# A change to a kernel

A Trainium2 kernel in raw Bass. Each change is traced through the code before it is run; then its result is given, and at the end why.

## The inputs

From the reference program:

~~~python
kernel_name = 'mk_sandwich_d1_jaxref_r8_140a74'
~~~

The reference program's inputs, by name, type and shape:

~~~text
L0_attn_x: float32 [2, 1024, 128]
L0_attn_wq: float32 [128, 1024]
L0_attn_wk_down: float32 [128, 64]
L0_attn_wv_down: float32 [128, 64]
L0_attn_wk_up: float32 [32, 128]
L0_attn_wv_up: float32 [32, 128]
L0_attn_wo: float32 [1024, 128]
L0_ffn_gate_weight: float32 [32, 128]
L0_ffn_gate_bias: float32 [32]
L0_ffn_w_gate: float32 [32, 128, 64]
L0_ffn_w_up: float32 [32, 128, 64]
L0_ffn_w_down: float32 [32, 64, 128]
L0_ffn_shared_w_gate: float32 [128, 64]
L0_ffn_shared_w_up: float32 [128, 64]
L0_ffn_shared_w_down: float32 [64, 128]
L0_ffn_anchor_w_gate: float32 [16, 128, 32]
L0_ffn_anchor_w_up: float32 [16, 128, 32]
L0_ffn_anchor_w_down: float32 [16, 32, 128]
~~~

## The kernel

This version passes the check below. Parts that the changes do not touch are left out, as marked.

~~~python
from contextlib import ExitStack
import concourse.bass as bass
from concourse import mybir
ACT = mybir.ActivationFunctionType
ALU = mybir.AluOpType
AX = mybir.AxisListType
F32 = mybir.dt.float32
F32R = mybir.dt.float32r
BF16 = mybir.dt.bfloat16
U32 = mybir.dt.uint32
P = 128
B, T, D = 2, 1024, 128
HEADS, GROUPS, HD, LAT = 8, 2, 128, 32
REP = HEADS // GROUPS
CH = 512
TPC = CH // P
CPB = T // CH
NCH = B * CPB
NT = B * T // P
SCALE = HD ** -0.5
EPS = 1e-5
QROWS = 3 * LAT
SHIFTS = 2
KROWS = QROWS + SHIFTS
MASK = -1e30
E, EI = 32, 64
L, LI = 16, 32
SI = 64
EG, ETOP, GTOP = 4, 6, 2
EPG = E // EG
ET, LT = E * EI // P, L * LI // P
MT = ET + LT + 1
SHARED = MT - 1
EQ, LQ = EI // ET, LI // LT
NU = NCH * MT
WROWS = 3 * E + L
ROUTED_SCALE, ANCHOR_ALPHA = 0.2, 0.1
BIG = 3.0e38
SENTINEL = 3.2e38
CHUNKS = [(b, c if b == 0 else CPB - 1 - c) for b in range(B) for c in range(CPB)]
CHUNK = [CPB * b + c for b, c in CHUNKS]
BLOCKS = [(b, c, g) for b, c in CHUNKS for g in range(GROUPS)]
NB = len(BLOCKS)
BANKS = 6
KTBUF = 4
QRING = 3
HRING = 3
WSPLITS = range(0, MT, 3)
ROUTE_COST = (30, 30, 120, 19, 44, 23, 23, 22, 20, 48, 29, 50, 180, 59, 52, 49, 42, 18, 29, 27, 29, 27, 29, 27)
ROUTE_STEPS = len(ROUTE_COST)
ROUTED = {k: n for n, k in enumerate(k for k in range(NU) if k % MT != SHARED)}
def kts(n):
    return TPC * (BLOCKS[n][1] + 1)
def first_col(n, kt):
    return P * max(0, kt - TPC * BLOCKS[n][1])
def pack(cols):
    return 4 if cols == P else 2 if cols == 2 * P else 1
def p1_steps(n):
    c = BLOCKS[n][1]
    out = []
    for i in range(TPC) if n else reversed(range(TPC)):
        own = pack(P * (i + 1))
        out += [("p1", n, i, j, 0, 1) for j in range(REP) if c]
        out += [("p1", n, i, j, c, own) for j in range(0, REP, own)]
    return out
def p1_cols(ev):
    _, n, i, j, h, wide = ev
    return CH if h < BLOCKS[n][1] else P * (i + 1)
def p2_steps(n):
    return [("p2", n, kt, j, w) for kt in range(kts(n)) for w in [pack(CH - first_col(n, kt))] for j in range(0, REP, w)]
WARM = 14
LATE = 82
PACE = 0.5
HOP = 10
PE_DEPTH = 17
DMA_TRIP = 200
class Order:
    def __init__(self):
        self.steps = {}
        self.bank = {}
        self.before = {}
    def step(self, engine, ev, cost, rank, *after, bank=0, until=None):
        assert ev not in self.steps, ev
        self.steps[ev] = (engine, cost, rank, [a for a in after if a], bank, until)
    def settle(self):
        steps = self.steps
        left = {ev: len(set(s[3])) for ev, s in steps.items()}
        next_of = {}
        for ev, s in steps.items():
# ... lines 90 to 95 left out
        for ev in steps:
            if not left[ev]:
                ready[steps[ev][0]].append(ev)
        def banks_at(width):
            opens = []
            for b in range(0, BANKS, width):
                at = 0
                for u in users[b:b + width]:
                    gone = steps[u][5] if u else None
                    at = max(at, 0 if u is None else end[gone] + HOP if gone in end else 1 << 60)
                mate = users[b ^ 1]
                opens.append((at, width == 1 and (mate is None or steps[mate][5] in end), b))
            return opens
# ... lines 109 to 142 left out
def plan():
    o = Order()
    step = o.step
    def chunk_of(n):
        b, c, _ = BLOCKS[n]
        return CPB * b + c
# ... lines 149 to 178 left out
        rank = 1.85 if g else 0.7
# ... lines 180 to 183 left out
        rank = 0.75 + 0.02 * j
# ... lines 185 to 189 left out
        rank = 2.2 if c == 1 else c + 1.5
# ... lines 191 to 203 left out
    for n in range(NB):
        b, c, g = BLOCKS[n]
        m = chunk_of(n)
        rank = n + 0.2 if n > 1 else 1.2
        if n:
            step("PE", ("proj", n), 70, rank, ("xT_lo", m), ("a_lo",), bank=1, until=("q_lo", n))
            step("ACT", ("q_hi", n), 60, rank, ("proj", n), n >= 2 and ("q_dma", n - 1))
            step("DVE", ("q_lo", n), 69, rank, ("q_hi", n), n >= 2 and ("q_dma", n - 1))
            step("SP", ("q_dma", n), 180, rank, ("q_lo", n), n >= QRING and p2_steps(n - QRING)[-1])
        ks = [("k_dma", CPB * b + cc) if CPB * b + cc else ("k0_lo", g) for cc in range(c + 1)]
        vs = [("v_copy", CPB * b + cc) for cc in range(c + 1)]
        steps = p1_steps(n)
        for x, ev in enumerate(steps):
            rank = n + 0.9 * x / len(steps) + 0.9
            _, _, i, j, h, wide = ev
            cols = p1_cols(ev)
            peak = ("max", *ev[1:])
            qs = [("q_dma", n)] if n else [("q0_lo", jj) for jj in range(j, j + wide)]
            step("PE", ev, wide * max(19, cols * 23 // CH) + 16 * (h == c), rank, *qs, *ks, ("consts",), bank=1, until=peak)
            step("DVE", peak, 15 + wide * cols * 104 // 1000, rank, ev, n >= 2 and ("nm_split", n - 2))
        step("DVE", ("nm_split", n), 45, n + 1, *[("max", *ev[1:]) for ev in steps], n >= 1 and ("shift", n - 1))
        step("PE", ("shift", n), 60, n + 1, ("nm_split", n), bank=1, until=("shift_copy", n))
        step("ACT", ("shift_copy", n), 60, n + 1, ("shift", n), n >= 2 and ("s_dma", n - 2))
        step("SP", ("s_dma", n), 60, n + 1, ("shift_copy", n))
        steps = p2_steps(n)
        for x, ev in enumerate(steps):
            _, _, kt, j, w = ev
            rank = n + 2 + x / len(steps)
            cols = CH - first_col(n, kt)
            diag = kt >= TPC * c
            step("PE", ev, max(19, cols * w * 23 // CH) + 16 * diag, rank, ("s_dma", n), b and ("unit_rows",), bank=1, until=("exp", *ev[1:]))
            old = KT[n, kt] - KTBUF
            done = None
            if old >= 0:
                on, okt = KT_AT[old]
                done = ("ones", on, okt) if okt % 2 == 0 else ("add", on, okt, 1)
            step("ACT", ("exp", *ev[1:]), 22 + w * cols * 80 // 1000, rank, ev, old >= 0 and ("pv", *KT_AT[old]), done)
            if j + w == REP:
                exps = [("exp", *e[1:]) for e in steps if e[2] == kt]
                step("PE", ("pv", n, kt), 10 + cols * 17 // 100, rank - 0.2, *exps, *vs,
                     kt == 0 and n >= 1 and ("yl", n - 1))
                if kt % 2:
                    for half in range(2):
                        step("POOL", ("add", n, kt, half), 2 * (8 + cols * 252 // 1000), rank - 0.1, ("pv", n, kt - 1),
                             *[e for e in exps if e[3] // 2 <= half])
                    step("PE", ("ones", n, kt - 1), 10 + (CH - first_col(n, kt - 1)) * 17 // 100, rank - 0.2, ("add", n, kt, 0), ("add", n, kt, 1),
                     kt == 1 and n >= 1 and ("recip", n - 1))
        step("DVE", ("recip", n), 170, n + 2, ("ones", n, kts(n) - 2))
        step("DVE", ("yl", n), 70, n + 2, ("recip", n), ("pv", n, kts(n) - 1), n >= GROUPS and ("post_out", n // GROUPS - 1))
    for m in range(NCH):
        rank = GROUPS * m + 3.6
        prior = m >= 1
        step("PE", ("post_out", m), 190, rank, ("yl", GROUPS * m + 1), ("yl", GROUPS * m), bank=1, until=("post_nrm", m))
        step("DVE", ("post_mom", m), 126, rank, ("post_out", m))
        step("POOL", ("post_rstd", m), 170, rank, ("post_mom", m))
        step("ACT", ("post_nrm", m), 165, rank, ("post_rstd", m), prior and ("post_T", m - 1))
        step("POOL", ("post_add", m), 129, rank, ("post_nrm", m))
        if m:
            rank = LATE + MT * m
        pace = PACE if m else 0
# ... lines 264 to 275 left out
        step("ACT", ("cwT_copy", m), 45, rank + pace * ROUTE_STEPS, ("post_cwT", m), prior and ("cwb", 0, m - 1), prior and ("cwb", 1, m - 1))
        for part in range(2):
            step("PE", ("cwb", part, m), 50, rank + pace * ROUTE_STEPS, ("cwT_copy", m), bank=1, until=("cwb_copy", part, m))
            step("ACT", ("cwb_copy", part, m), 60, rank + pace * ROUTE_STEPS, ("cwb", part, m),
                 m >= 2 and ("mul", MT * (m - 1) - 2))
    step("POOL", ("tables",), 600, 2.5, ("xn_rstd", 0))
    for a in range(3):
        step("SP", ("load", a), 200, 2, ("am2",) if a == 0 else ("wsplit", a - 1, WSPLITS[-1]))
        for t in WSPLITS:
            step("POOL", ("wsplit", a, t), 210, 3 + 2 * a + t / MT, ("wsplit", a, t - 3) if t else ("load", a), ("k_dma", NCH - 1) if a == 2 and t == 0 else None)
    last_exp = ("exp", *p2_steps(NB - 1)[-1][1:])
    for k in range(NU):
        m, t = divmod(k, MT)
        rank = 100 + k
        need = [("post_T_lo", m)] + ([("wsplit", 2, WSPLITS[-1]), last_exp] if k == 0 else [])
        if t != SHARED:
            step("PE", ("g", k), 68, rank, *need, k >= 1 and (("g", k - 1) if (k - 1) % MT != SHARED else ("u", k - 1)), bank=1, until=("silu", k))
            step("ACT", ("silu", k), 60, rank, ("g", k), k >= HRING and ("h", k - HRING), k == 0 and ("ones", NB - 1, kts(NB - 1) - 2))
            step("POOL", ("mul", k), 130, rank, ("silu", k), *([("cwb_copy", 0, m), ("cwb_copy", 1, m)] if t == 0 else []))
            step("PE", ("u", k), 68, rank + 0.5, ("g", k), bank=1, until=("lo", k))
            step("DVE", ("h", k), 69, rank - 1, ("mul", k), ("u", k))
        else:
            step("PE", ("u", k), 68, rank, *need, ("g", k - 1), bank=1, until=("lo", k))
            step("ACT", ("silu", k), 60, rank, ("u", k), k >= HRING and ("h", k - HRING))
            step("DVE", ("h", k), 69, rank - 1, ("silu", k), ("u", k))
        step("ACT", ("hi", k), 60, rank - 2, ("h", k), k >= HRING and ("down", k - HRING))
        step("DVE", ("lo", k), 69, rank - 2, ("hi", k))
        step("PE", ("down", k), 68, rank - 3, ("lo", k), k >= 1 and ("down", k - 1), k == 0 and ("yl", NB - 1), t == 0 and m >= 1 and ("fin_copy", m - 1))
    for m in range(NCH):
        rank = 100 + MT * m + MT + 1
        step("ACT", ("fin_copy", m), 60, 0, ("down", MT * m + MT - 1), m >= 1 and ("fin_T", m - 1))
        step("PE", ("fin_T", m), 110, rank, ("fin_copy", m), bank=1, until=("fin_nrm", m))
        step("DVE", ("fin_mom", m), 126, rank, ("fin_T", m))
        step("POOL", ("fin_rstd", m), 170, rank, ("fin_mom", m))
# ... lines 310 to 313 left out
KT_AT = [(n, kt) for n in range(NB) for kt in range(kts(n))]
KT = {at: k for k, at in enumerate(KT_AT)}
PLACED, PLAN = plan()
BANK, BEFORE = PLACED.bank, PLACED.before
def count(engine, *kinds):
    return {ev: k + 1 for k, ev in enumerate(e for e in PLAN[engine] if e[0] in kinds)}
MISC = count("PE", "xT", "k0", "q0", "kproj", "vproj", "proj", "am", "am2", "shift", "post_out", "post_T", "post_logits", "post_cwT", "cwb", "fin_T")
SCORES = count("PE", "p1", "p2")
PV = count("PE", "pv")
ONES = count("PE", "ones")
G = count("PE", "g")
U = count("PE", "u")
DOWN = count("PE", "down")
HI = count("ACT", "xT_hi", "a3_hi", "a_hi", "k0_hi", "q0_hi", "k_hi", "q_hi", "post_T_hi")
NORMED = count("ACT", "xn_nrm", "post_nrm", "post_nrm2", "fin_nrm")
COPIED = count("ACT", "m_copy", "v_copy", "shift_copy", "cwT_copy", "cwb_copy", "post_tanh", "fin_copy")
EXP = count("ACT", "exp")
SILU = count("ACT", "silu")
H_HI = count("ACT", "hi")
LO = count("DVE", "xT_lo", "a3_lo", "a_lo", "k0_lo", "q0_lo", "k_lo", "q_lo", "post_T_lo")
MAX = count("DVE", "max")
MOM = count("DVE", "xn_mom", "post_mom", "post_mom2", "fin_mom")
H = count("DVE", "h")
H_LO = count("DVE", "lo")
RSTD = count("POOL", "xn_rstd", "post_rstd", "post_rstd2", "fin_rstd")
ADD = count("POOL", "add")
MUL = count("POOL", "mul")
WSPLIT = count("POOL", "wsplit")
LN = {ev: k for k, ev in enumerate(MOM)}
MOM_OF = {"xn_rstd": "xn_mom", "post_rstd": "post_mom", "post_rstd2": "post_mom2", "fin_rstd": "fin_mom",
          "xn_nrm": "xn_mom", "post_nrm": "post_mom", "post_nrm2": "post_mom2", "fin_nrm": "fin_mom"}
RSTD_OF = {"xn_nrm": "xn_rstd", "post_nrm": "post_rstd", "post_nrm2": "post_rstd2", "fin_nrm": "fin_rstd"}
def q_landed(n):
    return 16 * 3 * (n // QRING + (n % QRING > 0))
def build(nc, x, wq, small, wo, gate_bias, w_gate, w_up, w_down,
          shared_w_gate, shared_w_up, shared_w_down, anchor_w_gate, anchor_w_up, anchor_w_down, out):
    with ExitStack() as ctx:
        def sb(name, shape, dt=F32):
            return ctx.enter_context(nc.sbuf_tensor(name, shape, dt))
        def sem(name):
            return ctx.enter_context(nc.semaphore(name))
# ... lines 355 to 357 left out
        kst = sb("kst", [P, GROUPS, B * T], F32R)
        qst = sb("qst", [P, QRING, REP, CH], F32R)
# ... lines 360 to 365 left out
        with nc.sbuf_tensor("k_hi", [GROUPS * LAT, CH], F32R) as k_hi, nc.sbuf_tensor("k_lo", [GROUPS * LAT, CH], F32R) as k_lo:
# ... lines 367 to 378 left out
        ident_bf = sb("ident_bf", [P, P], BF16)
        mask1 = sb("mask1", [P, P], BF16)
        mask2 = sb("mask2", [P, P], BF16)
        ones = sb("ones", [P, LAT])
# ... lines 383 to 386 left out
        half = sb("half", [P, 1])
# ... lines 388 to 408 left out
        rank = sb("rank", [P, TPC, EG])
# ... lines 410 to 421 left out
        with nc.sbuf_tensor("probs", [P, KTBUF, REP, CH], F32) as probs, nc.sbuf_tensor("raw", [P, MT * P], F32) as raw:
            pass
        silu = sb("silu", [P, HRING, CH])
# ... lines 425 to 434 left out
        ps = ctx.enter_context(nc.psum_tensor("ps", [P, BANKS, CH], F32))
        acc = ctx.enter_context(nc.psum_tensor("acc", [P, CH], F32))
        total = ctx.enter_context(nc.psum_tensor("total", [P, CH], F32))
        def bank(ev):
            return ps[:, BANK[ev], :]
        def tiles(ap):
            return ap.rearrange("p (t d) -> p t d", d=D)
        def normed_of(ev):
            return normed_x if ev[0] in ("xn_nrm", "fin_nrm") else normed_p
        def rows_of(c):
            return x_sb[:, TPC * c:TPC * c + TPC, :]
        def cols_of(c):
            return slice(CH * c, CH * c + CH)
# ... lines 448 to 472 left out
        unit_rows = sem("unit_rows")
# ... lines 474 to 482 left out
        exp_ready = sem("exp_ready")
# ... lines 484 to 490 left out
        g_full = sem("g_full")
        u_full = sem("u_full")
        silu_ready = sem("silu_ready")
# ... lines 494 to 504 left out
        def _(sp):
            def load_inner(experts, anchors, *shared):
                sp.dma_start(w_raw[:, 0:ET, :], experts.rearrange("p (t c) -> p t c", c=P)).then_inc(gu_w_in, 16)
                sp.dma_start(w_raw[:, ET:ET + LT, :], anchors.rearrange("p (t c) -> p t c", c=P)).then_inc(gu_w_in, 16)
                for r, part in enumerate(shared):
                    sp.dma_start(w_raw[:, SHARED, SI * r:SI * r + SI], part).then_inc(gu_w_in, 16)
            for ev in PLAN["SP"]:
                kind = ev[0]
# ... lines 513 to 518 left out
                elif kind == "load":
                    a = ev[1]
                    if a == 0:
                        sp.wait_ge(misc_full, max(MISC["am",], MISC["am2",]))
                        load_inner(w_gate, anchor_w_gate, shared_w_up, shared_w_gate)
                    elif a == 1:
# ... lines 525 to 531 left out
                elif kind == "k_dma":
                    c = ev[1]
                    sp.wait_ge(lo_ready, LO["k_lo", c])
                    for r, part in enumerate((k_hi, k_lo, k_hi)):
                        sp.dma_start(kst[LAT * r:LAT * r + LAT, :, cols_of(c)].bitcast(F32), part[:].bitcast(F32)).then_inc(k_in[c], 16)
                elif kind == "q_dma":
                    n = ev[1]
                    sp.wait_ge(lo_ready, LO["q_lo", n])
                    if n >= QRING:
                        sp.wait_ge(scores_full, SCORES[p2_steps(n - QRING)[-1]])
                    for r, part in enumerate((q_hi, q_hi, q_lo)):
                        sp.dma_start(qst[LAT * r:LAT * r + LAT, n % QRING, :, :].bitcast(F32), part[:].bitcast(F32)).then_inc(q_in[n % QRING], 16)
                elif kind == "s_dma":
                    n = ev[1]
                    sp.wait_ge(copied, COPIED["shift_copy", n])
                    if n >= QRING:
                        sp.wait_ge(scores_full, SCORES[p2_steps(n - QRING)[-1]])
                    sp.dma_start(qst[QROWS:KROWS, n % QRING, :, :].bitcast(F32), shift_rows[:, n % 2, :].bitcast(F32)).then_inc(shift_in[n % QRING], 16)
                elif kind == "store":
                    m = ev[1]
# ... lines 552 to 555 left out
        def _(pool):
            links = [0]
            def link(ins):
                links[0] += 1
                ins.then_inc(pool_link, 1)
                pool.wait_ge(pool_link, links[0])
            link(nc.gpsimd.memset(ident[:], 0.0))
            nc.gpsimd.affine_select(out=ident[:], in_=ident[:], compare_op=ALU.not_equal, fill=1.0, base=0,
                                    pattern=[[-1, P]], channel_multiplier=1).then_inc(identity, 1)
            pool.wait_ge(filled, 2)
            for ev in PLAN["POOL"]:
                kind = ev[0]
                if ev == ("xn_rstd", 0):
                    k = LN["xn_mom", 0]
                    pool.wait_ge(var0_ready, 1)
                    nc.gpsimd.tensor_tensor(rstd[:, k], var_eps[:, k], half[:].to_broadcast([P, TPC]), ALU.pow).then_inc(rstd_ready, 1)
                elif kind == "wk3":
                    pool.wait_ge(small_in, 16)
                    wk = wkv[:, 0:GROUPS * LAT].rearrange("p (l g) -> p g l", g=GROUPS)
                    for g in range(GROUPS):
# ... lines 576 to 581 left out
                elif kind in ("xn_rstd", "post_rstd", "post_rstd2", "fin_rstd"):
                    mom = (MOM_OF[kind], ev[1])
                    k = LN[mom]
                    pool.wait_ge(mom_ready, MOM[mom])
                    nc.gpsimd.tensor_scalar(neg_mean[:, k], mv[:, k, :, 0], -1.0, None, ALU.mult)
                    link(nc.gpsimd.tensor_scalar(var_eps[:, k], mv[:, k, :, 1], EPS, None, ALU.add))
# ... lines 588 to 599 left out
                elif kind == "tables":
# ... lines 601 to 606 left out
                    nc.gpsimd.affine_select(out=v, in_=v, compare_op=ALU.not_equal, fill=1.0, base=-3 * E,
                                            pattern=[[-1, L], [0, LQ]], channel_multiplier=1).then_inc(tables, 1)
                    nc.gpsimd.iota(anchor_lo[:], pattern=[[E // L, L]], base=0, channel_multiplier=0,
                                   allow_small_or_imprecise_dtypes=True).then_inc(tables, 1)
                    link(nc.gpsimd.memset(lower[:], 0.0))
                    nc.gpsimd.affine_select(out=lower[:], in_=lower[:], compare_op=ALU.is_ge, fill=1.0, base=0,
                                            pattern=[[-1, EG], [1, EG]], channel_multiplier=0).then_inc(tables, 1)
                    nc.gpsimd.memset(cand[:, :, E:E + 2], SENTINEL).then_inc(tables, 1)
                elif kind == "add":
                    _, n, kt, part = ev
                    k = KT[n, kt]
                    js = slice(2 * part, 2 * part + 2)
                    cols = slice(first_col(n, kt), CH)
                    into = probs[:, (k - 1) % KTBUF, js, cols]
                    pool.wait_ge(pv_done, PV["pv", n, kt - 1])
                    pool.wait_ge(exp_ready, max(EXP["exp", *e[1:]] for e in p2_steps(n) if e[2] == kt and e[3] // 2 <= part))
                    nc.gpsimd.tensor_tensor(into, into, probs[:, k % KTBUF, js, cols], ALU.add).then_inc(added, 1)
                elif kind == "post_add":
                    m = ev[1]
                    pool.wait_ge(normed_ready, NORMED["post_nrm", m])
                    nc.gpsimd.tensor_tensor(rows_of(CHUNK[m]), rows_of(CHUNK[m]), normed_p[:], ALU.add).then_inc(resid_ready, 1)
                elif kind == "fin_add":
                    m = ev[1]
                    pool.wait_ge(normed_ready, NORMED["fin_nrm", m])
                    nc.gpsimd.tensor_tensor(rows_of(CHUNK[m]), rows_of(CHUNK[m]), normed_x[:], ALU.add).then_inc(y_ready, 1)
                elif kind == "wsplit":
                    _, a, t = ev
                    ts = slice(t, min(MT if a == 0 else SHARED, t + 3))
                    if t == 0 and a == 0:
                        pool.wait_ge(gu_w_in, 16 * 4)
                    elif t == 0 and a == 1:
                        pool.wait_ge(gu_w_in, 16 * 6)
                    elif t == 0:
                        pool.wait_ge(down_w_in, 16 * 3)
                        pool.wait_ge(k_in[NCH - 1], 16 * 3)
                    if a < 2:
                        link(nc.gpsimd.tensor_copy(w_hi[:, a, ts, :], w_raw[:, ts, :]))
# ... lines 644 to 650 left out
                elif kind == "mul":
                    k = ev[1]
                    m, t = divmod(k, MT)
                    pool.wait_ge(silu_ready, SILU["silu", k])
                    if t == 0:
                        pool.wait_ge(copied, max(COPIED["cwb_copy", part, m] for part in range(2)))
                    nc.gpsimd.tensor_tensor(silu[:, k % HRING, :], silu[:, k % HRING, :], cwb[:, m % 2, t // ET, :], ALU.mult).then_inc(scaled_ready, 1)
        @block.scalar
        def _(act):
            for ev in PLAN["ACT"]:
# ... lines 661 to 673 left out
                elif kind == "k0_hi":
                    g = ev[1]
                    act.wait_ge(misc_full, MISC["k0", g])
                    nc.scalar.activation(kst[0:QROWS, g, cols_of(0)], bank(("k0", g))[0:QROWS], ACT.Copy).then_inc(hi_ready, 1)
                elif kind == "q0_hi":
                    j = ev[1]
                    act.wait_ge(misc_full, MISC["q0", j])
                    nc.scalar.activation(qst[0:QROWS, 0, j, :], bank(("q0", j))[0:QROWS], ACT.Copy).then_inc(hi_ready, 1)
                elif ev == ("xn_nrm", 0):
                    k = LN["xn_mom", 0]
# ... lines 684 to 708 left out
                elif kind in ("xT_hi", "post_T_hi"):
                    c = ev[1] if kind == "xT_hi" else CHUNK[ev[1]]
                    full = (kind[:-3], ev[1])
                    act.wait_ge(misc_full, MISC[full])
                    if kind == "post_T_hi":
                        act.wait_ge(misc_full, max(MISC["proj", GROUPS * ev[1] + 1], MISC["vproj", c], MISC["kproj", c] if c else MISC["k0", GROUPS - 1]))
                    nc.scalar.activation(xT_hi[:, cols_of(c)], bank(full), ACT.Copy).then_inc(hi_ready, 1)
                elif kind == "k_hi":
                    c = ev[1]
# ... lines 718 to 721 left out
                elif kind == "q_hi":
                    n = ev[1]
                    act.wait_ge(misc_full, MISC["proj", n])
                    if n >= 2:
                        act.wait_ge(q_in[(n - 1) % QRING], q_landed(n - 1))
                    nc.scalar.activation(q_hi[:], bank(("proj", n)), ACT.Copy).then_inc(hi_ready, 1)
                elif kind == "m_copy":
                    act.wait_ge(misc_full, MISC["am2",])
                    nc.scalar.activation(m_sb[:].rearrange("p g d -> p (g d)"), bank(("am2",))[:, 0:GROUPS * D], ACT.Copy).then_inc(copied, 1)
                elif kind == "v_copy":
                    c = ev[1]
                    act.wait_ge(misc_full, MISC["vproj", c])
                    nc.scalar.activation(v_sb[:, TPC * c:TPC * c + TPC, :].rearrange("p t l -> p (t l)"),
                                         bank(("vproj", c))[:, 0:TPC * GROUPS * LAT], ACT.Copy).then_inc(copied, 1)
                elif kind == "shift_copy":
                    n = ev[1]
                    act.wait_ge(misc_full, MISC["shift", n])
                    if n >= 2:
                        act.wait_ge(shift_in[(n - 2) % QRING], 16 * ((n - 2) // QRING + 1))
                    nc.scalar.activation(shift_rows[:, n % 2, :], bank(("shift", n))[0:SHIFTS * REP], ACT.Copy).then_inc(copied, 1)
                elif kind == "exp":
                    _, n, kt, j, w = ev
                    k = KT[n, kt]
                    full = ("p2", *ev[1:])
                    cols = CH - first_col(n, kt)
                    act.wait_ge(scores_full, SCORES[full])
                    if k >= KTBUF:
                        on, okt = KT_AT[k - KTBUF]
                        act.wait_ge(pv_done, PV["pv", on, okt])
                        if okt % 2:
                            act.wait_ge(added, ADD["add", on, okt, 1])
                        else:
                            act.wait_ge(ones_done, ONES["ones", on, okt])
                    nc.scalar.activation(probs[:, k % KTBUF, j:j + w, CH - cols:CH], bank(full)[:, 0:w * cols].rearrange("p (w c) -> p w c", w=w), ACT.Exp).then_inc(exp_ready, 1)
                elif kind == "post_tanh":
                    m = ev[1]
                    act.wait_ge(misc_full, MISC["post_logits", m])
                    if m >= 1:
                        act.wait_ge(route_done, ROUTE_STEPS * (m - 1) + 1)
                    nc.scalar.activation(enx[:].rearrange("p t e -> p (t e)"), bank(("post_logits", m))[:, 0:TPC * E], ACT.Tanh, scale=0.5).then_inc(copied, 1)
                elif kind == "cwT_copy":
                    m = ev[1]
                    act.wait_ge(misc_full, MISC["post_cwT", m])
                    if m >= 1:
                        act.wait_ge(misc_full, max(MISC["cwb", part, m - 1] for part in range(2)))
                    nc.scalar.activation(cwT[:], bank(("post_cwT", m)).bitcast(BF16)[0:WROWS, 0:CH], ACT.Copy).then_inc(copied, 1)
                elif kind == "cwb_copy":
                    _, part, m = ev
                    act.wait_ge(misc_full, MISC["cwb", part, m])
                    if m >= 2:
                        act.wait_ge(scaled_ready, MUL["mul", MT * (m - 1) - 2])
                    nc.scalar.activation(cwb[:, m % 2, part, :], bank(("cwb", part, m)), ACT.Copy, scale=(1.0, ANCHOR_ALPHA)[part]).then_inc(copied, 1)
                elif kind == "silu":
                    k = ev[1]
# ... lines 776 to 778 left out
                    if k >= HRING:
                        act.wait_ge(h_ready, H["h", k - HRING])
                    if k in ROUTED:
                        act.wait_ge(g_full, G["g", k])
                        nc.scalar.activation(silu[:, k % HRING, :], bank(("g", k)), ACT.Silu).then_inc(silu_ready, 1)
                    else:
                        act.wait_ge(u_full, U["u", k])
                        nc.scalar.activation(silu[0:SI, k % HRING, :], bank(("u", k))[SI:P], ACT.Silu).then_inc(silu_ready, 1)
                elif kind == "hi":
                    k = ev[1]
                    rows = P if k in ROUTED else SI
                    act.wait_ge(h_ready, H["h", k])
                    if k >= HRING:
                        act.wait_ge(down_done, DOWN["down", k - HRING])
                    nc.scalar.activation(h_hi[0:rows, k % HRING, :], bank(("u", k))[0:rows], ACT.Copy).then_inc(h_hi_ready, 1)
                elif kind == "fin_copy":
                    m = ev[1]
# ... lines 796 to 800 left out
        def _(dve):
            links = [0]
            def link(ins):
                links[0] += 1
                ins.then_inc(vec_link, 1)
                dve.wait_ge(vec_link, links[0])
            def moments(ev, src):
                k = LN[ev]
                if MOM[ev] > 1:
                    dve.wait_ge(mom_ready, MOM[ev] - 1)
                for t in range(TPC):
                    last = nc.vector.bn_stats(stats[:, t, :], src[:, t, :])
                link(last)
                for t in range(TPC):
                    last = nc.vector.bn_aggr(mv[:, k, t, :], stats[:, t, :])
                last.then_inc(mom_ready, 1)
            def halves(dst_hi, dst_lo, src):
                link(nc.vector.tensor_copy(dst_hi, src))
                return nc.vector.tensor_tensor(dst_lo, src, dst_hi.bitcast(F32), ALU.subtract)
            nc.vector.memset(half[:], -0.5).then_inc(filled, 1)
            nc.vector.memset(ones[:], 1.0).then_inc(filled, 1)
            nc.vector.memset(kst[QROWS:KROWS, :, 0:T].bitcast(F32), 1.0).then_inc(unit_rows, 1)
            for ev in PLAN["DVE"]:
                kind = ev[0]
# ... lines 825 to 831 left out
                elif kind == "unit_rows":
                    nc.vector.memset(kst[QROWS:KROWS, :, T:].bitcast(F32), 1.0).then_inc(unit_rows, 1)
                elif kind == "wkv_split":
                    dve.wait_ge(small_in, 16)
# ... lines 836 to 880 left out
                elif kind == "max":
                    _, n, i, j, h, w = ev
                    full = ("p1", *ev[1:])
                    keys = p1_cols(full)
                    dve.wait_ge(scores_full, SCORES[full])
                    nc.vector.tensor_reduce(nmax_h[:, n % 2, i, j:j + w, h], bank(full)[:, 0:w * keys].rearrange("p (w k) -> p w k", w=w),
                                            AX.X, ALU.max, negate=True).then_inc(max_ready, 1)
                elif kind == "nm_split":
                    n = ev[1]
                    dve.wait_ge(max_ready, max(MAX["max", *e[1:]] for e in p1_steps(n)))
                    left = nmax_h[:, n % 2, :, :, 0]
                    if BLOCKS[n][1]:
# ... lines 893 to 898 left out
                elif kind == "recip":
                    n = ev[1]
                    dve.wait_ge(ones_done, ONES["ones", n, kts(n) - 2])
                    link(nc.vector.transpose(rb[:], total[:]))
                    link(nc.vector.reciprocal(inverse[:], rb[:].rearrange("p (q l) -> p q l", l=LAT)[:, :, 0]))
                    nc.vector.transpose(rb[:].rearrange("p (q l) -> p q l", l=LAT), inverse[:].unsqueeze(2).to_broadcast([P, CH // LAT, LAT])).then_inc(recip_ready, 1)
                elif kind == "yl":
                    n = ev[1]
                    dve.wait_ge(recip_ready, n + 1)
                    dve.wait_ge(pv_done, PV["pv", n, kts(n) - 1])
                    if n >= GROUPS:
                        dve.wait_ge(misc_full, MISC["post_out", n // GROUPS - 1])
                    nc.vector.tensor_tensor(ylat[:, BLOCKS[n][2], :], acc[:], rb[:], ALU.mult).then_inc(ylat_ready, 1)
                elif kind == "post_mom":
                    dve.wait_ge(misc_full, MISC["post_out", ev[1]])
# ... lines 914 to 991 left out
                elif kind == "h":
# ... lines 993 to 997 left out
                    else:
                        dve.wait_ge(silu_ready, SILU["silu", k])
                    up = bank(("u", k))[0:rows]
                    nc.vector.tensor_tensor(up, silu[0:rows, k % HRING, :], up, ALU.mult).then_inc(h_ready, 1)
                elif kind == "lo":
                    k = ev[1]
                    rows = P if k in ROUTED else SI
                    dve.wait_ge(h_hi_ready, H_HI["hi", k])
                    nc.vector.tensor_tensor(h_lo[0:rows, k % HRING, :], bank(("u", k))[0:rows], h_hi[0:rows, k % HRING, :].bitcast(F32), ALU.subtract).then_inc(h_lo_ready, 1)
        @block.tensor
        def _(pe):
            def bank_turn(ev):
                for user in BEFORE[ev]:
                    kind = user[0]
                    if kind == "p1":
                        pe.wait_ge(max_ready, MAX["max", *user[1:]])
                    elif kind == "p2":
                        pe.wait_ge(exp_ready, EXP["exp", *user[1:]])
                    elif kind in ("xT", "post_T"):
                        pe.wait_ge(lo_ready, LO[kind + "_lo", user[1]])
                    elif kind == "kproj":
                        pe.wait_ge(lo_ready, LO["k_lo", user[1]])
                    elif kind == "proj":
                        pe.wait_ge(lo_ready, LO["q_lo", user[1]])
                    elif kind == "am":
                        pe.wait_ge(lo_ready, LO["a_lo",])
                    elif kind in ("k0", "q0"):
                        pe.wait_ge(lo_ready, LO[kind + "_lo", user[1]])
                    elif kind == "am2":
                        pe.wait_ge(copied, COPIED["m_copy",])
                    elif kind == "vproj":
                        pe.wait_ge(copied, COPIED["v_copy", user[1]])
                    elif kind == "shift":
                        pe.wait_ge(copied, COPIED["shift_copy", user[1]])
                    elif kind == "post_logits":
                        pe.wait_ge(copied, COPIED["post_tanh", user[1]])
                    elif kind == "post_cwT":
                        pe.wait_ge(copied, COPIED["cwT_copy", user[1]])
                    elif kind == "cwb":
                        pe.wait_ge(copied, COPIED["cwb_copy", *user[1:]])
                    elif kind == "post_out":
                        pe.wait_ge(normed_ready, NORMED["post_nrm", user[1]])
                    elif kind == "fin_T":
                        pe.wait_ge(normed_ready, NORMED["fin_nrm", user[1]])
                    elif kind == "g":
                        pe.wait_ge(silu_ready, SILU["silu", user[1]])
                    else:
                        pe.wait_ge(h_lo_ready, H_LO["lo", user[1]])
            def three(dst, lhs, rhs):
                nc.tensor.matmul(dst, lhs[0], rhs[0], start=True, stop=False)
                nc.tensor.matmul(dst, lhs[0], rhs[1], start=False, stop=False)
                return nc.tensor.matmul(dst, lhs[1], rhs[0], start=False, stop=True)
            pe.wait_ge(identity, 1)
            pe.wait_ge(filled, 2)
            for ev in PLAN["PE"]:
# ... lines 1053 to 1056 left out
                elif kind == "k0":
# ... lines 1058 to 1061 left out
                    own = slice(QROWS * g, QROWS * g + QROWS)
                    three(bank(ev)[0:QROWS], (wk3_hi[:, own], wk3_lo[:, own]), (xT_hi[:, cols_of(0)], xT_lo[:, cols_of(0)])).then_inc(misc_full, 1)
                elif kind == "q0":
                    j = ev[1]
                    pe.wait_ge(lo_ready, max(LO["a3_lo",], LO["xT_lo", 0]))
                    bank_turn(ev)
                    own = slice(QROWS * j, QROWS * j + QROWS)
                    three(bank(ev)[0:QROWS], (a3_hi[:, own], a3_lo[:, own]), (xT_hi[:, cols_of(0)], xT_lo[:, cols_of(0)])).then_inc(misc_full, 1)
                elif kind == "am":
                    pe.wait_ge(up_scaled, 1)
# ... lines 1072 to 1109 left out
                elif kind == "proj":
# ... lines 1111 to 1113 left out
                    heads = slice(REP * LAT * g, REP * LAT * (g + 1))
                    pe.wait_ge(lo_ready, max(LO["a_lo",], LO["xT_lo", m]))
                    bank_turn(ev)
                    three(bank(ev), (a_hi[:, heads], a_lo[:, heads]), (xT_hi[:, cols_of(m)], xT_lo[:, cols_of(m)])).then_inc(misc_full, 1)
                elif kind == "p1":
                    _, n, i, j, h, w = ev
                    b, c, g = BLOCKS[n]
                    if n:
                        pe.wait_ge(q_in[n % QRING], q_landed(n))
                    else:
                        pe.wait_ge(lo_ready, max(LO["q0_lo", jj] for jj in range(j, j + w)))
                    for kc in range(CPB * b, CPB * b + c + 1):
                        if kc:
# ... lines 1127 to 1130 left out
                    bank_turn(ev)
                    at = T * b + CH * h
                    keys = p1_cols(ev)
                    s = bank(ev)[:, 0:w * keys].rearrange("p (w k) -> p w k", w=w)
                    for r in range(w):
                        last = nc.tensor.matmul(s[:, r, :], qst[0:QROWS, n % QRING, j + r, P * i:P * i + P], kst[0:QROWS, g, at:at + keys],
                                                start=(r == 0), stop=(h < c))
                    if h == c:
                        last = nc.tensor.matmul(s[:, :, P * i:P * i + P], ident_bf[:], mask1[:].unsqueeze(1).to_broadcast([P, w, P]), start=False, stop=True)
                    last.then_inc(scores_full, 1)
                elif kind == "shift":
                    n = ev[1]
                    pe.wait_ge(nm2_ready, n + 1)
                    bank_turn(ev)
                    for i in range(TPC):
                        last = nc.tensor.transpose(bank(ev)[0:SHIFTS * REP, P * i:P * i + P], nm2[:, i].rearrange("p a j -> p (a j)").bitcast(F32), ident[:])
                    last.then_inc(misc_full, 1)
                elif kind == "p2":
                    _, n, kt, j, w = ev
                    b, c, g = BLOCKS[n]
                    diag = kt >= TPC * c
                    cols = CH - first_col(n, kt)
                    pe.wait_ge(shift_in[n % QRING], 16 * (n // QRING + 1))
                    pe.wait_ge(unit_rows, b + 1)
                    bank_turn(ev)
                    at = T * b + P * kt
                    s = bank(ev)[:, 0:w * cols].rearrange("p (w c) -> p w c", w=w)
                    last = nc.tensor.matmul(s, kst[0:KROWS, g, at:at + P], qst[0:KROWS, n % QRING, j:j + w, CH - cols:CH], start=True, stop=not diag)
                    if diag:
                        last = nc.tensor.matmul(s[:, :, 0:P], ident_bf[:], mask2[:].unsqueeze(1).to_broadcast([P, w, P]), start=False, stop=True)
                    last.then_inc(scores_full, 1)
                elif kind == "pv":
                    _, n, kt = ev
                    b, c, g = BLOCKS[n]
                    cols = slice(first_col(n, kt), CH)
                    pe.wait_ge(exp_ready, max(EXP["exp", *e[1:]] for e in p2_steps(n) if e[2] == kt))
                    if kt == 0:
                        if n >= 1:
                            pe.wait_ge(ylat_ready, n)
                        pe.wait_ge(copied, max(COPIED["v_copy", CPB * b + cc] for cc in range(c + 1)))
                    for j in range(REP):
                        last = nc.tensor.matmul(acc[LAT * j:LAT * j + LAT, cols], v_sb[:, (T // P) * b + kt, LAT * g:LAT * g + LAT], probs[:, KT[n, kt] % KTBUF, j, cols],
                                                start=(kt == 0), stop=(kt == kts(n) - 1))
                    last.then_inc(pv_done, 1)
                elif kind == "ones":
                    _, n, kt = ev
                    cols = slice(first_col(n, kt), CH)
                    pe.wait_ge(added, max(ADD["add", n, kt + 1, part] for part in range(2)))
                    if kt == 0 and n >= 1:
                        pe.wait_ge(recip_ready, n)
# ... lines 1181 to 1209 left out
                elif kind == "cwb":
# ... lines 1211 to 1213 left out
                    bank_turn(ev)
                    nc.tensor.matmul(bank(ev), sel[:, part, :], cwT[:], start=True, stop=True).then_inc(misc_full, 1)
                elif kind == "g":
                    k = ev[1]
# ... lines 1218 to 1223 left out
                    bank_turn(ev)
                    three(bank(ev), (w_hi[:, 0, t, :], w_lo[:, 0, t, :]), (xT_hi[:, cols], xT_lo[:, cols])).then_inc(g_full, 1)
                elif kind == "u":
                    k = ev[1]
# ... lines 1228 to 1230 left out
                    bank_turn(ev)
                    three(bank(ev), (w_hi[:, a, t, :], w_lo[:, a, t, :]), (xT_hi[:, cols], xT_lo[:, cols])).then_inc(u_full, 1)
                elif kind == "down":
                    k = ev[1]
# ... lines 1235 to 1237 left out
                    if k == 0:
                        pe.wait_ge(ylat_ready, NB)
                    if t == 0 and m >= 1:
                        pe.wait_ge(copied, COPIED["fin_copy", m - 1])
                    hi, lo = h_hi[0:rows, k % HRING, :], h_lo[0:rows, k % HRING, :]
                    nc.tensor.matmul(acc[:], wd_hi[0:rows, t, :], hi, start=(t == 0), stop=False)
                    nc.tensor.matmul(acc[:], wd_hi[0:rows, t, :], lo, start=False, stop=False)
                    nc.tensor.matmul(acc[:], wd_lo[0:rows, t, :], hi, start=False, stop=(t == MT - 1)).then_inc(down_done, 1)
                elif kind == "fin_T":
                    m = ev[1]
# ... lines 1248 to 1252 left out
_NAMES = ["attn_x", "attn_wq", "small", "attn_wo", "ffn_gate_bias",
          "ffn_w_gate", "ffn_w_up", "ffn_w_down", "ffn_shared_w_gate", "ffn_shared_w_up", "ffn_shared_w_down", "ffn_anchor_w_gate",
          "ffn_anchor_w_up", "ffn_anchor_w_down"]
_SMALL = ["attn_wk_down", "attn_wv_down", "attn_wk_up", "attn_wv_up", "ffn_gate_weight"]
def kernel(**inputs):
# ... lines 1258 to 1260 left out
    def inner(w, q):
        n, d, i = w.shape
        return w.reshape(n, d, i // q, q).transpose(1, 2, 0, 3).reshape(d, n * i)
    def outer(w, q):
        n, i, d = w.shape
        return w.reshape(n, i // q, q, d).transpose(0, 2, 1, 3).reshape(n * q, i // q * d)
# ... lines 1267 to 1285 left out
    for name in _NAMES:
        a = np.ascontiguousarray(given[name])
        arrays[f"in_{name}"] = a
        args.append(nc.dram_tensor(f"in_{name}", a.shape, mybir.dt.from_np(a.dtype), kind="ExternalInput").ap())
    args.append(nc.dram_tensor("result", (B, T, D), F32, kind="ExternalOutput").ap())
# ... lines 1291 to 1294 left out
~~~

## The check

Each version is built for the chip and then run in the instruction-level simulator with its race detector on. The run must end, and the outputs must be finite and agree with the reference within bounds. A version can fail by a data race, a semaphore race, a deadlock, NaN or inf, wrong values, a read of memory that it has not written, or a refusal by the build. The simulator fills memory that was never written with NaN and refuses most reads of bytes that still belong to an earlier tile.

## Change 1, to the kernel above

~~~diff
--- before.py
+++ after.py
@@ -66,8 +66,22 @@
 def p1_cols(ev):
     _, n, i, j, h, wide = ev
     return CH if h < BLOCKS[n][1] else P * (i + 1)
+def on_diagonal(n, kt):
+    return kt >= TPC * BLOCKS[n][1]
 def p2_steps(n):
-    return [("p2", n, kt, j, w) for kt in range(kts(n)) for w in [pack(CH - first_col(n, kt))] for j in range(0, REP, w)]
+    out = []
+    for kt in range(kts(n)):
+        at = first_col(n, kt)
+        if on_diagonal(n, kt):
+            out.append(("p2", n, kt, 0, REP, at, P))
+            at += P
+        if at < CH:
+            w = CH // (CH - at)
+            w = 4 if w == 4 else 2 if w == 2 else 1
+            out += [("p2", n, kt, j, w, at, CH - at) for j in range(0, REP, w)]
+    return out
+def halves_of(ev):
+    return {j // 2 for j in range(ev[3], ev[3] + ev[4])}
 WARM = 14
 LATE = 82
 PACE = 0.5
@@ -227,25 +241,25 @@
         step("SP", ("s_dma", n), 60, n + 1, ("shift_copy", n))
         steps = p2_steps(n)
         for x, ev in enumerate(steps):
-            _, _, kt, j, w = ev
+            _, _, kt, j, w, at, own = ev
             rank = n + 2 + x / len(steps)
             cols = CH - first_col(n, kt)
-            diag = kt >= TPC * c
-            step("PE", ev, max(19, cols * w * 23 // CH) + 16 * diag, rank, ("s_dma", n), b and ("unit_rows",), bank=1, until=("exp", *ev[1:]))
+            masked = on_diagonal(n, kt) and at == first_col(n, kt)
+            step("PE", ev, max(19, own * w * 23 // CH) + 25 * masked, rank, ("s_dma", n), b and ("unit_rows",), bank=1, until=("exp", *ev[1:]))
             old = KT[n, kt] - KTBUF
             done = None
             if old >= 0:
                 on, okt = KT_AT[old]
                 done = ("ones", on, okt) if okt % 2 == 0 else ("add", on, okt, 1)
-            step("ACT", ("exp", *ev[1:]), 22 + w * cols * 80 // 1000, rank, ev, old >= 0 and ("pv", *KT_AT[old]), done)
-            if j + w == REP:
+            step("ACT", ("exp", *ev[1:]), 22 + w * own * 80 // 1000, rank, ev, old >= 0 and ("pv", *KT_AT[old]), done)
+            if ev == [e for e in steps if e[2] == kt][-1]:
                 exps = [("exp", *e[1:]) for e in steps if e[2] == kt]
                 step("PE", ("pv", n, kt), 10 + cols * 17 // 100, rank - 0.2, *exps, *vs,
                      kt == 0 and n >= 1 and ("yl", n - 1))
                 if kt % 2:
                     for half in range(2):
                         step("POOL", ("add", n, kt, half), 2 * (8 + cols * 252 // 1000), rank - 0.1, ("pv", n, kt - 1),
-                             *[e for e in exps if e[3] // 2 <= half])
+                             *[e for e in exps if half in halves_of(e)])
                     step("PE", ("ones", n, kt - 1), 10 + (CH - first_col(n, kt - 1)) * 17 // 100, rank - 0.2, ("add", n, kt, 0), ("add", n, kt, 1),
                      kt == 1 and n >= 1 and ("recip", n - 1))
         step("DVE", ("recip", n), 170, n + 2, ("ones", n, kts(n) - 2))
@@ -290,7 +304,8 @@
         need = [("post_T_lo", m)] + ([("wsplit", 2, WSPLITS[-1]), last_exp] if k == 0 else [])
         if t != SHARED:
             step("PE", ("g", k), 68, rank, *need, k >= 1 and (("g", k - 1) if (k - 1) % MT != SHARED else ("u", k - 1)), bank=1, until=("silu", k))
-            step("ACT", ("silu", k), 60, rank, ("g", k), k >= HRING and ("h", k - HRING), k == 0 and ("ones", NB - 1, kts(NB - 1) - 2))
+            step("ACT", ("silu", k), 60, rank, ("g", k), k >= HRING and ("h", k - HRING), k == 0 and ("ones", NB - 1, kts(NB - 1) - 2),
+                 1 <= k < HRING and ("silu", k - 1))
             step("POOL", ("mul", k), 130, rank, ("silu", k), *([("cwb_copy", 0, m), ("cwb_copy", 1, m)] if t == 0 else []))
             step("PE", ("u", k), 68, rank + 0.5, ("g", k), bank=1, until=("lo", k))
             step("DVE", ("h", k), 69, rank - 1, ("mul", k), ("u", k))
@@ -619,7 +634,7 @@
                     cols = slice(first_col(n, kt), CH)
                     into = probs[:, (k - 1) % KTBUF, js, cols]
                     pool.wait_ge(pv_done, PV["pv", n, kt - 1])
-                    pool.wait_ge(exp_ready, max(EXP["exp", *e[1:]] for e in p2_steps(n) if e[2] == kt and e[3] // 2 <= part))
+                    pool.wait_ge(exp_ready, max(EXP["exp", *e[1:]] for e in p2_steps(n) if e[2] == kt and part in halves_of(e)))
                     nc.gpsimd.tensor_tensor(into, into, probs[:, k % KTBUF, js, cols], ALU.add).then_inc(added, 1)
                 elif kind == "post_add":
                     m = ev[1]
@@ -740,10 +755,9 @@
                         act.wait_ge(shift_in[(n - 2) % QRING], 16 * ((n - 2) // QRING + 1))
                     nc.scalar.activation(shift_rows[:, n % 2, :], bank(("shift", n))[0:SHIFTS * REP], ACT.Copy).then_inc(copied, 1)
                 elif kind == "exp":
-                    _, n, kt, j, w = ev
+                    _, n, kt, j, w, at, cols = ev
                     k = KT[n, kt]
                     full = ("p2", *ev[1:])
-                    cols = CH - first_col(n, kt)
                     act.wait_ge(scores_full, SCORES[full])
                     if k >= KTBUF:
                         on, okt = KT_AT[k - KTBUF]
@@ -752,7 +766,7 @@
                             act.wait_ge(added, ADD["add", on, okt, 1])
                         else:
                             act.wait_ge(ones_done, ONES["ones", on, okt])
-                    nc.scalar.activation(probs[:, k % KTBUF, j:j + w, CH - cols:CH], bank(full)[:, 0:w * cols].rearrange("p (w c) -> p w c", w=w), ACT.Exp).then_inc(exp_ready, 1)
+                    nc.scalar.activation(probs[:, k % KTBUF, j:j + w, at:at + cols], bank(full)[:, 0:w * cols].rearrange("p (w c) -> p w c", w=w), ACT.Exp).then_inc(exp_ready, 1)
                 elif kind == "post_tanh":
                     m = ev[1]
                     act.wait_ge(misc_full, MISC["post_logits", m])
@@ -1146,18 +1160,17 @@
                         last = nc.tensor.transpose(bank(ev)[0:SHIFTS * REP, P * i:P * i + P], nm2[:, i].rearrange("p a j -> p (a j)").bitcast(F32), ident[:])
                     last.then_inc(misc_full, 1)
                 elif kind == "p2":
-                    _, n, kt, j, w = ev
+                    _, n, kt, j, w, first, cols = ev
                     b, c, g = BLOCKS[n]
-                    diag = kt >= TPC * c
-                    cols = CH - first_col(n, kt)
+                    masked = on_diagonal(n, kt) and first == first_col(n, kt)
                     pe.wait_ge(shift_in[n % QRING], 16 * (n // QRING + 1))
                     pe.wait_ge(unit_rows, b + 1)
                     bank_turn(ev)
                     at = T * b + P * kt
                     s = bank(ev)[:, 0:w * cols].rearrange("p (w c) -> p w c", w=w)
-                    last = nc.tensor.matmul(s, kst[0:KROWS, g, at:at + P], qst[0:KROWS, n % QRING, j:j + w, CH - cols:CH], start=True, stop=not diag)
-                    if diag:
-                        last = nc.tensor.matmul(s[:, :, 0:P], ident_bf[:], mask2[:].unsqueeze(1).to_broadcast([P, w, P]), start=False, stop=True)
+                    last = nc.tensor.matmul(s, kst[0:KROWS, g, at:at + P], qst[0:KROWS, n % QRING, j:j + w, first:first + cols], start=True, stop=not masked)
+                    if masked:
+                        last = nc.tensor.matmul(s, ident_bf[:], mask2[:].unsqueeze(1).to_broadcast([P, w, P]), start=False, stop=True)
                     last.then_inc(scores_full, 1)
                 elif kind == "pv":
                     _, n, kt = ev
~~~

### Trace

1. Hunks in order.
 - `on_diagonal` is new. `p2_steps` now emits seven-field events `("p2", n, kt, j, w, at, cols)`, and `halves_of` is new.
 - Plan: the costs of p2 and exp change, the `pv` trigger becomes "last event of this kt", and the `add` dependencies use `halves_of`.
 - Plan: `silu` gains a dependency on `("silu", k - 1)` for k = 1, 2.
 - POOL `add`: the `exp_ready` threshold is selected by `part in halves_of(e)`.
 - ACT `exp`: unpacks seven fields and writes `probs[..., j:j + w, at:at + cols]`.
 - PE `p2`: reads query columns `first:first + cols`; the mask matmul covers the whole of `s`.

2. Event lists by hand, with TPC = 4, CH = 512 and diagonal index d = kt - 4c.
 - d=0: (0,4,0,128), then at=128, 512//384 = 1, so four events (j,1,128,384).
 - d=1: (0,4,128,128), then at=256, w=2, events j=0,2 with 256 columns.
 - d=2: (0,4,256,128), then (0,4,384,128).
 - d=3: (0,4,384,128), then at=512, nothing more.
 - Off the diagonal: at=0, w=1, four events of 512 columns.
 A block with c=0 has 5+3+2+1 = 11 events, and with c=1 it has 16+11 = 27. The old lists gave 4+4+2+1 = 11 and 27. The two d=2 events differ in `at`, so `assert ev not in self.steps` holds.

3. Are all probs bytes that `pv` reads written? `pv` reads columns `first_col:CH` for j=0..3. d=0: 0..127 by the w=4 event, 128..511 by four events. d=1: 128..255, then 256..511 for j 0-1 and 2-3. d=2: 256..383 and 384..511. d=3: 384..511. The union is complete, and no two exps of one kt overlap.

4. PSUM shapes. w*cols is 512, 384, 512 or 512, so every event fits one 2 KiB bank. `s` for a masked event is [128,4,128]; the first matmul has `start=True` over all 512 columns and the mask matmul accumulates with `start=False` over the same columns. By the Trainium skill's PSUM rules the first clears the bank's bits and sets them on its columns, so the second adds. An unmasked event has `stop=not masked`, True, alone. The exp reads exactly `0:w * cols`, all written.

5. Is the mask on the right columns? The old code masked `s[:, :, 0:P]`, the queries at first_col..first_col+127. The new masked event has `first == first_col` and cols = 128, the same queries. The following event has `first = first_col + P`, so `masked` is False; those queries lie after this key tile and need no mask. Could an off-diagonal event be masked? `on_diagonal` excludes it. The values agree with the old arithmetic.

6. Operand legality. The moving operand `qst[0:KROWS, slot, 0:4, first:first+128]` is two free dimensions, the form the d=3 event already had. The mask operand `[P, w, P]` has w=4. The activation output `[P, w, cols]` matches its rearranged input for w = 1, 2, 4. Nothing new for the engines.

7. Name agreement. EXP is keyed on `("exp", *ev[1:])`, made in the plan from the same tuple; `bank_turn` uses `EXP["exp", *user[1:]]`, ACT uses `full = ("p2", *ev[1:])`, and `last_exp` is built from `p2_steps`. `diag` has no printed reader left. Lines inside `settle` and the early plan are left out.

8. `pv` creation. `ev == [e for e in steps if e[2] == kt][-1]` is true once per kt, so `pv`, both `add`s and `ones` are each created once. The old test `j + w == REP` would have fired twice on d=0; the new one does not.

9. Does `add` half 1 lose a needed wait? It touches js 2..3. For odd d=1 the covering events are the w=4 one and j=2,w=2, both in `halves_of`. Half 0 takes the w=4 one and j=0. Off the diagonal, j=2,3 and j=0,1. Each half waits for every exp that writes its rows. It also waits `pv_done` for kt-1, and that `pv` waited on all exps of kt-1, so its in-place destination is written and already read.

10. Reuse of the probs slot. The exp for k≥4 waits `pv_done` of the old tile and, if okt is odd, `added >= ADD["add", on, okt, 1]`. This protects the rows of half 0 only if add 0 is counted before add 1. Formerly add 1's dependencies contained add 0's, and now they do not. Can add 1 be placed first? Its last dependency is exp j=3 or j=2; add 0's is j=1 or j=0. p2 ranks rise with x and all become ready on `s_dma`; the exps follow with rising rank. So add 0 is ready no later, and with equal ranks it was inserted first. For d=3 the dependencies of both halves are identical, as they were. The selection lines in `settle` are left out, so this closes on ranks and readiness, with some doubt.

11. Middle trip: block with c=1, kt=5 (d=1), k%4 slot s. Exps: w=4 at 128, j=0 at 256, j=2 at 256. Add 0 waits the second count, add 1 the third, `ones` for kt=4 waits the larger of the two ADD counts, and `pv` waits the third exp. All producers precede their consumers in a plan built from the same edges, so there is no cycle.

12. qst reuse. `q_dma` and `s_dma` for n≥3 wait on `SCORES[p2_steps(n - QRING)[-1]]`, the d=3 event, highest in rank of its block. Matmuls complete in program order by the skill's tensor page, so a count reached covers all earlier ones. Whether PE places it last in its block depends on ranks, as before; the last event is even the same shape.

13. silu. `silu` is allocated after the scope of `probs` closes, so it may take the bytes of probs. The printed plan makes only silu 0 wait for the last `ones`; silu 1 and 2 had no ordering to it. The new edge puts 1 and 2 after 0 on ACT, so the wait executed for silu 0 also precedes their issue. k=3 needs `h` 0, which follows silu 0. Is the edge circular? silu k-1 depends on `g` k-1, and `g` k follows `g` k-1; no. The code for k=0 is partly left out.

14. Does the last `pv` read probs after silu 0 starts? The final `ones` depends on both adds, which together need all exps of that kt; `pv` needs the same exps without the adds, so it is ready sooner, at equal rank. ACT `silu` 0's exact wait is not printed, and neither is every tensor allocated over the old probs bytes.

15. Bank turns. Each p2's bank is released by its own exp, `until=("exp", *ev[1:])`, and PE waits that exp's count for the previous user. Exp and the next matmul in a bank are therefore ordered, whatever the new widths.

16. Weighing. No certain fault appears: coverage, masks, keys and thresholds agree. The riskiest new access is the overwrite by exp of rows of half 0 that add 0 read, closed by `act.wait_ge(added, ADD["add", on, okt, 1])` with add 0 ahead in plan order. The residual risk is a data race from the reshuffled schedule in unprinted places. The forecast is a pass.

Verdict before the run: it passes the check (chance of passing: 84 in 100).

### Result

The version passed the check. It also gave the right result on a Trainium2 chip.

## Why change 1 passed

A near version failed with a data race:

~~~text
RaceCondition: Single-core race (core 0)
WRITE(silu) without proper synchronization with prior op READ(probs) which is PE instruction #991, but this WRITE is only synchronized with PE instructions through #989.
Prior Instruction I-5816 :  PE Matmult out=[dt.float32@total_set+16384:[[512, 32], [1, 512]]] in=[dt.float32@probs_set+512:[[8192, 128], [1, 512]], dt.float32@ones_set:[[32, 128], [1, 32]]] start_tensor_calc=True stop_tensor_calc=False tile_size=(128, 32) tile_position=(0, 32) 
[cut]
~~~

From that version to this one:

~~~diff
--- before.py
+++ after.py
@@ -305,5 +305,6 @@
         if t != SHARED:
             step("PE", ("g", k), 68, rank, *need, k >= 1 and (("g", k - 1) if (k - 1) % MT != SHARED else ("u", k - 1)), bank=1, until=("silu", k))
-            step("ACT", ("silu", k), 60, rank, ("g", k), k >= HRING and ("h", k - HRING), k == 0 and ("ones", NB - 1, kts(NB - 1) - 2))
+            step("ACT", ("silu", k), 60, rank, ("g", k), k >= HRING and ("h", k - HRING), k == 0 and ("ones", NB - 1, kts(NB - 1) - 2),
+                 1 <= k < HRING and ("silu", k - 1))
             step("POOL", ("mul", k), 130, rank, ("silu", k), *([("cwb_copy", 0, m), ("cwb_copy", 1, m)] if t == 0 else []))
             step("PE", ("u", k), 68, rank + 0.5, ("g", k), bank=1, until=("lo", k))
~~~

The easiest place to break is the reuse of the `probs` bytes by `silu`, which is allocated after the scope of `probs` closes. In the plan only `silu` 0 carries the dependency on `("ones", NB - 1, kts(NB - 1) - 2)`. Before the added edge, `silu` 1 and 2 needed only their `g`, so the ACT order could put them ahead of `silu` 0.

The near version's message shows this. A WRITE(silu) was ordered only through PE #989, while #991, a `ones` matmul, still read `probs_set+512`. With `KTBUF` 4 that is slot 0, j = 1, 512 columns, which fits kt 0 of the last block (`KT` 44). The writer is likely `silu` 1, whose ring slot begins at element 512; the message does not give its index.

The differing line `1 <= k < HRING and ("silu", k - 1)` puts 1 and 2 behind 0. ACT is strict FIFO (skill page), so the wait for `silu` 0 holds them as well. From k = 3 on, `act.wait_ge(h_ready, H["h", k - HRING])` orders them. The wait executed for `silu` 0 is in left-out lines. In the passing kernel before the change, the printed lines show only plan order as protection, likely `silu` 0 placed first. The deciding rule comes from the code and the message.

The trace in hindsight. Step 13 decided it: it found the shared bytes, the missing ordering of `silu` 1 and 2, and the edge that closes it. Recounting 11 and 27 events, the PSUM widths and the k = 3 case gives the same values; Step 16 names the exp overwrite as the riskiest access, yet the near version raced at the access of step 13. Steps 10, 13 and 14 rest partly on left-out lines: the selection in `settle`, the wait for `silu` 0, and the other tensors over the old `probs` bytes. The result settles those doubts for this schedule in the simulator, and the chip run gave the right result.

To carry over. When changed steps or costs can reorder a generated plan, check every early writer of reused bytes, here each of the first `HRING` `silu` writes: a dependency placed only on k == 0 protects the others only if the plan keeps them behind it, and a plan edge makes sure of that.
